# A change to a kernel

A Trainium2 kernel in Tile. Each change is traced through the code before it is run; then its result is given, and at the end why.

## The inputs

From the reference program:

~~~python
kernel_name = 'mk_sandwich_d2_jaxref_r8_b8f403'
~~~

The reference program's inputs, by name, type and shape:

~~~text
L0_attn_x: float32 [4, 1024, 128]
L0_attn_W_in: float32 [512, 128]
L0_attn_conv_w: float32 [256, 1, 3]
L0_attn_conv_b: float32 [256]
L0_attn_W_xproj: float32 [40, 256]
L0_attn_W_dt: float32 [256, 8]
L0_attn_b_dt: float32 [256]
L0_attn_A_log: float32 [256, 16]
L0_attn_D: float32 [256]
L0_attn_W_out: float32 [128, 256]
L0_ffn_gate_w: float32 [8, 128]
L0_ffn_W1: float32 [8, 128, 512]
L0_ffn_b1: float32 [8, 512]
L0_ffn_W2: float32 [8, 512, 128]
L0_ffn_b2: float32 [8, 128]
L0_ffn_sW1: float32 [128, 512]
L0_ffn_sb1: float32 [512]
L0_ffn_sW2: float32 [512, 128]
L0_ffn_sb2: float32 [128]
L1_attn_Wq: float32 [128, 512]
L1_attn_Wkv: float32 [128, 1024]
L1_attn_Wout: float32 [512, 128]
L1_attn_lambda_q1: float32 [32]
L1_attn_lambda_k1: float32 [32]
L1_attn_lambda_q2: float32 [32]
L1_attn_lambda_k2: float32 [32]
L1_attn_gamma: float32 [64]
L1_ffn_ln1_w: float32 [128]
L1_ffn_ln1_b: float32 [128]
L1_ffn_ln2_w: float32 [128]
L1_ffn_ln2_b: float32 [128]
L1_ffn_smha_sim: float32 [128, 8]
L1_ffn_smha_gates: float32 [8]
L1_ffn_q_proj: float32 [8, 128, 128]
L1_ffn_k_proj: float32 [8, 128, 128]
L1_ffn_v_proj: float32 [8, 128, 128]
L1_ffn_o_proj: float32 [8, 128, 128]
L1_ffn_moe_sim: float32 [128, 8]
L1_ffn_moe_gates: float32 [8]
L1_ffn_w1: float32 [8, 128, 128]
L1_ffn_w2: float32 [8, 128, 128]
~~~

## The kernel

This version passes the check below.

~~~python
import math
from contextlib import ExitStack
import concourse.bass as bass
import concourse.tile as tile
from concourse import mybir
from concourse._compat import with_exitstack
from concourse.masks import make_causal_mask, make_identity
F32 = mybir.dt.float32
AF = mybir.ActivationFunctionType
ALU = mybir.AluOpType
AX = mybir.AxisListType
PSUM = bass.MemoryType.PSUM
DRAM = bass.MemoryType.DRAM
P = 128
B, T, C = 4, 1024, 128
NB = T // P
HALF = 512
LN_EPS = 1e-5
NS, DTR, DE = 16, 8, 256
NPROJ = DTR + 2 * NS
E, FF = 8, 512
NK = FF // P
H, HD = 8, 32
LAMBDA_INIT = 0.8 - 0.6 * math.exp(-0.3 * 1)
RMS_EPS = 1e-8
V_CW, V_CB, V_BDT, V_D, V_A = 0, 3, 4, 5, 6
NV = V_A + NS
def bc(ap, shape):
    return ap.unsqueeze(len(shape) - 1).to_broadcast(shape)
@with_exitstack
def model_kernel(ctx: ExitStack, tc: tile.TileContext, a: dict, out: bass.AP, phases: int = 4):
    nc = tc.nc
    const = ctx.enter_context(tc.tile_pool(name="const", bufs=1))
    small = ctx.enter_context(tc.tile_pool(name="small", bufs=3))
    x_d = a["x"].rearrange("b (n p) c -> b p n c", p=P)
    out_d = out.rearrange("b (n p) c -> b p n c", p=P)
    xs = [const.tile([P, NB, C], F32, name=f"x{b}") for b in range(B)]
    nc.sync.dma_start(xs[0], x_d[0])
    wa = tc.alloc_tile_pool(name="wa", bufs=1, side="right")
    def load(pool, name, shape, src, eng):
        t = pool.tile(shape, F32, name=name)
        eng.dma_start(t, src)
        return t
    vec = load(wa, "vec", [P, 2, NV], a["vec"].rearrange("(h p) v -> p h v", p=P), nc.scalar)
    w_in = load(wa, "w_in", [P, 2 * DE * 1], a["w_in"][:, 0 : 2 * DE], nc.scalar)
    w_x = load(wa, "w_x", [P, 2, NPROJ], a["w_x"].rearrange("(h p) r -> p h r", p=P), nc.scalar)
    w_dt = load(wa, "w_dt", [DTR, DE], a["w_dt"], nc.scalar)
    w_o = load(wa, "w_o", [P, 2, C], a["w_o"].rearrange("(h p) c -> p h c", p=P), nc.scalar)
    for b in range(1, B):
        nc.sync.dma_start(xs[b], x_d[b])
    gate_w = load(wa, "gate_w", [P, E], a["gate_w"], nc.sync)
    b1 = load(wa, "b1", [P, (E + 1) * NK], a["b1"], nc.sync)
    b2 = load(wa, "b2", [E + 1, C], a["b2"], nc.sync)
    w1 = wa.tile([P, E + 1, FF], F32, name="w1")
    w2 = wa.tile([P, E + 1, NK, C], F32, name="w2")
    nc.sync.dma_start(w1[:, 0:E, :], a["w1"].rearrange("e c f -> c e f"))
    nc.sync.dma_start(w1[:, E, :], a["sw1"])
    nc.sync.dma_start(w2[:, 0:E, :, :], a["w2"].rearrange("e (k p) c -> p e k c", p=P))
    nc.sync.dma_start(w2[:, E, :, :], a["sw2"].rearrange("(k p) c -> p k c", p=P))
    ident = const.tile([P, P], F32, name="ident")
    make_identity(nc, ident)
    eps = const.tile([P, 1], F32, name="eps")
    nc.vector.memset(eps, LN_EPS)
    before = const.tile([P, E, E], F32, name="before")
    nc.vector.memset(before, 0.0)
    for e in range(1, E):
        nc.vector.memset(before[:, e, 0:e], 1.0)
    sel = const.tile([E + 1, E, P], F32, name="sel")
    nc.vector.tensor_copy(sel, bc(ident[0 : E + 1, 0:E], [E + 1, E, P]))
    def ln_stats(src, n):
        st = small.tile([P, NB, 6], F32, name="ln_st")
        mv = small.tile([P, NB, 2], F32, name="ln_mv")
        for i in range(n):
            nc.vector.bn_stats(st[:, i, :], src[:, i, :])
            nc.vector.bn_aggr(mv[:, i, :], st[:, i, :])
        sd = small.tile([P, NB], F32, name="ln_sd")
        nc.scalar.activation(sd[:, 0:n], mv[:, 0:n, 1], AF.Sqrt, bias=eps)
        rs = small.tile([P, NB], F32, name="ln_rs")
        nc.vector.reciprocal(rs[:, 0:n], sd[:, 0:n])
        return mv, rs
    def layernorm(dst, src, n):
        mv, rs = ln_stats(src, n)
        for i in range(n):
            nc.vector.tensor_scalar(
                dst[:, i, :], src[:, i, :], mv[:, i, 0:1], rs[:, i : i + 1], ALU.subtract, ALU.mult
            )
    def add_layernorm(dst, src, n, pool):
        y = pool.tile([P, n, C], F32, name="ln_y")
        layernorm(y, src, n)
        nc.vector.tensor_tensor(dst, dst, y, ALU.add)
    def transpose_blocks(dst, src, n, pool, tag):
        for g in range(0, n, 4):
            ps = pool.tile([P, HALF], F32, name="tr_ps", tag=tag)
            m = min(4, n - g)
            for i in range(m):
                nc.tensor.transpose(ps[:, i * P : (i + 1) * P], src[:, g + i, :], ident)
            nc.scalar.copy(dst[:, g * P : (g + m) * P], ps[:, 0 : m * P])
    def top2(dst, v, n, pool):
        shape = [P, n, E, E]
        other = v.unsqueeze(2).to_broadcast(shape)
        own = v.unsqueeze(3).to_broadcast(shape)
        gt = pool.tile(shape, F32, name="t2_gt")
        eq = pool.tile(shape, F32, name="t2_eq")
        nc.vector.tensor_tensor(gt, other, own, ALU.is_gt)
        nc.vector.tensor_tensor(eq, other, own, ALU.is_equal)
        nc.vector.tensor_tensor(eq, eq, before.unsqueeze(1).to_broadcast(shape), ALU.mult)
        nc.vector.tensor_tensor(gt, gt, eq, ALU.add)
        rank = pool.tile([P, n, E], F32, name="t2_rank")
        nc.vector.tensor_reduce(rank, gt, AX.X, ALU.add)
        nc.vector.tensor_single_scalar(dst, rank, 2.0, ALU.is_lt)
    def normalized(dst, w, n, pool):
        s = pool.tile([P, n], F32, name="nm_s")
        nc.vector.tensor_reduce(s, w, AX.X, ALU.add)
        r = pool.tile([P, n], F32, name="nm_r")
        nc.vector.reciprocal(r, s)
        nc.vector.tensor_tensor(dst, w, bc(r, [P, n, E]), ALU.mult)
    with ExitStack() as ph:
        p1 = ph.enter_context(tc.tile_pool(name="m1", bufs=1))
        p2 = ph.enter_context(tc.tile_pool(name="m2", bufs=2))
        ps = ph.enter_context(tc.tile_pool(name="m_ps", bufs=4, space=PSUM))
        ps_y = ph.enter_context(tc.tile_pool(name="m_psy", bufs=1, space=PSUM))
        dr = ph.enter_context(tc.tile_pool(name="m_dram", bufs=2, space=DRAM))
        neg_a = wa.tile([P, 2, NS], F32, name="neg_a")
        nc.scalar.activation(neg_a, vec[:, :, V_A : V_A + NS], AF.Exp)
        nc.vector.tensor_scalar_mul(neg_a, neg_a, -1.0)
        for b in range(B):
            xn = p1.tile([P, NB, C], F32, name="m_xn")
            layernorm(xn, xs[b], NB)
            xnT = p1.tile([P, T], F32, name="m_xnT")
            transpose_blocks(xnT, xn, NB, ps, "mps")
            u = p1.tile([P, 2, T + 2], F32, name="m_u")
            nc.gpsimd.memset(u[:, :, 0:1], 0.0)
            nc.gpsimd.memset(u[:, :, T + 1 : T + 2], 0.0)
            zs = p2.tile([P, 2, T], F32, name="m_zs")
            for j in range(4):
                for h in range(2):
                    cols = slice(h * HALF, (h + 1) * HALF)
                    pp = ps.tile([P, HALF], F32, name="m_pp", tag="mps")
                    nc.tensor.matmul(pp, w_in[:, j * P : (j + 1) * P], xnT[:, cols], start=True, stop=True)
                    if j < 2:
                        nc.vector.tensor_copy(u[:, j, 1 + h * HALF : 1 + (h + 1) * HALF], pp)
                    else:
                        nc.scalar.activation(zs[:, j - 2, cols], pp, AF.Silu)
            uc = p2.tile([P, 2, T], F32, name="m_uc")
            for j in range(2):
                cv = p2.tile([P, T], F32, name="m_cv", tag="m_tmp")
                nc.vector.tensor_scalar_mul(cv, u[:, j, 0:T], vec[:, j, V_CW : V_CW + 1])
                for k in range(1, 3):
                    nc.vector.scalar_tensor_tensor(
                        cv, u[:, j, k : k + T], vec[:, j, V_CW + k : V_CW + k + 1], cv, ALU.mult, ALU.add
                    )
                nc.scalar.activation(uc[:, j, :], cv, AF.Silu, bias=vec[:, j, V_CB : V_CB + 1])
            proj = p1.tile([NPROJ, T], F32, name="m_proj")
            for h in range(2):
                cols = slice(h * HALF, (h + 1) * HALF)
                pp = ps.tile([P, HALF], F32, name="m_pp", tag="mps")
                for j in range(2):
                    nc.tensor.matmul(pp[0:NPROJ, :], w_x[:, j, :], uc[:, j, cols], start=j == 0, stop=j == 1)
                nc.scalar.copy(proj[:, cols], pp[0:NPROJ, :])
            bc_d = dr.tile([NPROJ, T], F32, name="m_bcd")
            nc.sync.dma_start(bc_d, proj)
            delta = p2.tile([P, 2, T], F32, name="m_delta")
            du = p2.tile([P, 2, T], F32, name="m_du")
            for j in range(2):
                ex = p2.tile([P, T], F32, name="m_ex", tag="m_tmp")
                lg = p2.tile([P, T], F32, name="m_lg", tag="m_lg", bufs=1)
                bdt = vec[:, j, V_BDT : V_BDT + 1]
                for h in range(2):
                    cols = slice(h * HALF, (h + 1) * HALF)
                    pp = ps.tile([P, HALF], F32, name="m_pp", tag="mps")
                    nc.tensor.matmul(pp, w_dt[:, j * P : (j + 1) * P], proj[0:DTR, cols], start=True, stop=True)
                    nc.scalar.activation(ex[:, cols], pp, AF.Abs, bias=bdt)
                    nc.vector.tensor_scalar(delta[:, j, cols], pp, bdt, 0.0, ALU.add, ALU.max)
                nc.scalar.activation(ex, ex, AF.Exp, scale=-1.0)
                nc.scalar.activation(lg, ex, AF.Ln, bias=1.0)
                nc.vector.tensor_tensor(delta[:, j, :], delta[:, j, :], lg, ALU.add)
                nc.vector.tensor_scalar(lg, ex, 1.0, -1.0, ALU.add, ALU.add)
                nc.vector.tensor_tensor(ex, ex, lg, ALU.subtract)
                nc.vector.tensor_tensor(delta[:, j, :], delta[:, j, :], ex, ALU.add)
                nc.vector.tensor_tensor(du[:, j, :], delta[:, j, :], uc[:, j, :], ALU.mult)
            y_ps = [ps_y.tile([P, T], F32, name=f"m_y{j}") for j in range(2)]
            for n in range(NS):
                bt = p2.tile([P, T], F32, name="m_bt")
                nc.sync.dma_start(bt, bc_d[DTR + n, :].partition_broadcast(P))
                ct = p2.tile([P, T], F32, name="m_ct")
                nc.sync.dma_start(ct, bc_d[DTR + NS + n, :].partition_broadcast(P))
                for j in range(2):
                    da = p2.tile([P, T], F32, name="m_da")
                    nc.scalar.activation(da, delta[:, j, :], AF.Exp, scale=neg_a[:, j, n : n + 1])
                    hb = p2.tile([P, T], F32, name="m_hb")
                    nc.vector.tensor_tensor(hb, du[:, j, :], bt, ALU.mult)
                    hh = p2.tile([P, T], F32, name="m_hh")
                    nc.vector.tensor_tensor_scan(hh, da, hb, 0.0, ALU.mult, ALU.add)
                    nc.vector.tensor_tensor(hb, hh, ct, ALU.mult)
                    for h in range(2):
                        cols = slice(h * HALF, (h + 1) * HALF)
                        nc.tensor.matmul(y_ps[j][:, cols], ident, hb[:, cols], start=n == 0, stop=n == NS - 1)
            y = uc
            for j in range(2):
                nc.vector.scalar_tensor_tensor(
                    y[:, j, :], uc[:, j, :], vec[:, j, V_D : V_D + 1], y_ps[j], ALU.mult, ALU.add
                )
                nc.vector.tensor_tensor(y[:, j, :], y[:, j, :], zs[:, j, :], ALU.mult)
            for g in range(2):
                po = ps.tile([P, 4, C], F32, name="m_po", tag="mps")
                for i in range(4):
                    t0 = (g * 4 + i) * P
                    for j in range(2):
                        nc.tensor.matmul(po[:, i, :], y[:, j, t0 : t0 + P], w_o[:, j, :], start=j == 0, stop=j == 1)
                add_layernorm(xs[b][:, g * 4 : g * 4 + 4, :], po, 4, small)
    wb = ctx.enter_context(tc.tile_pool(name="wb", bufs=1, reuse_waits="tile"))
    w_q = load(wb, "w_q", [P, 2 * H * HD], a["w_q"], nc.sync)
    w_kv = load(wb, "w_kv", [P, 4 * H * HD], a["w_kv"], nc.sync)
    w_out = load(wb, "w_out", [P, 4, C], a["w_out"].rearrange("(k p) c -> p k c", p=P), nc.sync)
    lams = load(wb, "lams", [P, 4, HD], a["lams"].partition_broadcast(P).rearrange("p (k d) -> p k d", k=4), nc.sync)
    gam = load(wb, "gam", [P, 1], a["gam"].unsqueeze(1), nc.sync)
    lnw = load(wb, "lnw", [P, 4, C], a["lnw"].partition_broadcast(P).rearrange("p (k d) -> p k d", k=4), nc.sync)
    sims = load(wb, "sims", [P, 2 * E], a["sims"], nc.sync)
    gates = load(wb, "gates", [P, 2 * E], a["gates"].partition_broadcast(P), nc.sync)
    ew = {}
    for nm in ("q_proj", "k_proj", "v_proj", "o_proj", "e_w1", "e_w2"):
        ew[nm] = load(wb, nm, [P, E, P], a[nm].rearrange("e c h -> c e h"), nc.sync)
    def expert_bcast(combT, e, cols, pool, tag):
        k = combT.shape[0]
        bp = pool.tile([P, HALF], F32, name="eb_ps", tag=tag)
        nc.tensor.matmul(bp, sel[0:k, e, :], combT[:, cols], start=True, stop=True)
        return bp
    def comb_transpose(dst, src, k, pool, tag):
        for g in range(2):
            tp = pool.tile([P, HALF], F32, name="ct_ps", tag=tag)
            for i in range(4):
                nc.tensor.transpose(tp[0:k, i * P : (i + 1) * P], src[:, g * 4 + i, :], ident)
            nc.scalar.copy(dst[:, g * HALF : (g + 1) * HALF], tp[0:k, :])
    with ExitStack() as ph:
        p1 = ph.enter_context(tc.tile_pool(name="f1", bufs=1))
        p2 = ph.enter_context(tc.tile_pool(name="f2", bufs=2))
        p3 = ph.enter_context(tc.tile_pool(name="f3", bufs=3))
        ps_h = ph.enter_context(tc.tile_pool(name="f_psh", bufs=3, space=PSUM))
        ps_b = ph.enter_context(tc.tile_pool(name="f_psb", bufs=2, space=PSUM))
        ps_y = ph.enter_context(tc.tile_pool(name="f_psy", bufs=2, space=PSUM))
        ps_t = ph.enter_context(tc.tile_pool(name="f_pst", bufs=1, space=PSUM))
        for b in range(B if phases > 1 else 0):
            xn = p2.tile([P, NB, C], F32, name="f_xn")
            layernorm(xn, xs[b], NB)
            xnT = p2.tile([P, T], F32, name="f_xnT")
            transpose_blocks(xnT, xn, NB, ps_t, "fpt")
            lg = ps_t.tile([P, NB, E], F32, name="f_lg", tag="fpt")
            for i in range(NB):
                nc.tensor.matmul(lg[:, i, :], xnT[:, i * P : (i + 1) * P], gate_w, start=True, stop=True)
            mx = p1.tile([P, NB], F32, name="f_mx")
            nc.vector.tensor_reduce(mx, lg, AX.X, ALU.max)
            pr = p1.tile([P, NB, E], F32, name="f_pr")
            nc.vector.tensor_tensor(pr, lg, bc(mx, [P, NB, E]), ALU.subtract)
            nc.scalar.activation(pr, pr, AF.Exp)
            s2 = p1.tile([P, NB, E], F32, name="f_s2")
            top2(s2, pr, NB, p1)
            nc.vector.tensor_tensor(pr, pr, s2, ALU.mult)
            comb = p1.tile([P, NB, E + 1], F32, name="f_comb")
            nc.vector.memset(comb[:, :, E : E + 1], 1.0)
            normalized(comb[:, :, 0:E], pr, NB, p1)
            combT = p2.tile([E + 1, T], F32, name="f_combT")
            comb_transpose(combT, comb, E + 1, ps_t, "fpt")
            for h in range(2):
                cols = slice(h * HALF, (h + 1) * HALF)
                yp = ps_y.tile([P, HALF], F32, name="f_yp")
                nc.tensor.matmul(yp, b2, combT[:, cols], start=True, stop=False)
                def up(e):
                    ht = p3.tile([P, NK, HALF], F32, name="f_ht")
                    for k in range(NK):
                        hp = ps_h.tile([P, HALF], F32, name="f_hp")
                        nc.tensor.matmul(hp, w1[:, e, k * P : (k + 1) * P], xnT[:, cols], start=True, stop=True)
                        i = e * NK + k
                        nc.scalar.activation(ht[:, k, :], hp, AF.Gelu, bias=b1[:, i : i + 1])
                    if e < E:
                        bp = expert_bcast(combT, e, cols, ps_b, "fpb")
                        nc.vector.tensor_tensor(ht, ht, bp.unsqueeze(1).to_broadcast([P, NK, HALF]), ALU.mult)
                    return ht
                ht = up(0)
                for e in range(E + 1):
                    nxt = up(e + 1) if e < E else None
                    for k in range(NK):
                        nc.tensor.matmul(
                            yp, w2[:, e, k, :], ht[:, k, :], start=False, stop=e == E and k == NK - 1
                        )
                    ht = nxt
                yT = p2.tile([P, 4, P], F32, name="f_yT")
                nc.vector.tensor_copy(yT.rearrange("p a c -> p (a c)"), yp)
                tp = ps_t.tile([P, 4, C], F32, name="f_tp", tag="fpt")
                for i in range(4):
                    nc.tensor.transpose(tp[:, i, :], yT[:, i, :], ident)
                add_layernorm(xs[b][:, h * 4 : h * 4 + 4, :], tp, 4, small)
    wa.release()
    with ExitStack() as ph:
        p1 = ph.enter_context(tc.tile_pool(name="d1", bufs=1))
        p2 = ph.enter_context(tc.tile_pool(name="d2", bufs=2))
        ps_s = ph.enter_context(tc.tile_pool(name="d_pss", bufs=3, space=PSUM))
        ps_t = ph.enter_context(tc.tile_pool(name="d_pst", bufs=1, space=PSUM))
        ps_v = ph.enter_context(tc.tile_pool(name="d_psv", bufs=1, space=PSUM))
        lm = p1.tile([P, 2, HD], F32, name="d_lm")
        nc.vector.tensor_tensor(lm, lams[:, 0:4:2, :], lams[:, 1:4:2, :], ALU.mult)
        le = p1.tile([P, 2], F32, name="d_le")
        nc.vector.tensor_reduce(le, lm, AX.X, ALU.add)
        nc.scalar.activation(le, le, AF.Exp)
        nlam = p1.tile([P, 1], F32, name="d_nlam")
        nc.vector.tensor_tensor(nlam, le[:, 1:2], le[:, 0:1], ALU.subtract)
        nc.vector.tensor_scalar_add(nlam, nlam, -LAMBDA_INIT)
        rows = p1.tile([P, 4], F32, name="d_rows")
        nc.vector.memset(rows, 0.0)
        for r in range(4):
            nc.vector.memset(rows[r * HD : (r + 1) * HD, r : r + 1], 1.0)
        for k in range(4):
            nc.vector.tensor_scalar(w_out[:, k, :], w_out[:, k, :], gam, 1.0 - LAMBDA_INIT, ALU.mult, ALU.mult)
        for b in range(B if phases > 2 else 0):
            xn = p1.tile([P, NB, C], F32, name="d_xn")
            layernorm(xn, xs[b], NB)
            xnT = p1.tile([P, T], F32, name="d_xnT")
            transpose_blocks(xnT, xn, NB, ps_v, "dpv")
            qT = p1.tile([P, 4, T], F32, name="d_qT")
            kT = p1.tile([P, 4, T], F32, name="d_kT")
            for j in range(4):
                for h in range(2):
                    cols = slice(h * HALF, (h + 1) * HALF)
                    for dst, w, sc in ((qT, w_q, HD**-0.5), (kT, w_kv, 1.0)):
                        pp = ps_v.tile([P, HALF], F32, name="d_pp", tag="dpv")
                        nc.tensor.matmul(pp, w[:, j * P : (j + 1) * P], xnT[:, cols], start=True, stop=True)
                        nc.vector.tensor_scalar_mul(dst[:, j, cols], pp, sc)
            v = p1.tile([P, NB, 2 * H * HD], F32, name="d_v")
            for i in range(NB):
                pp = ps_v.tile([P, HALF], F32, name="d_pp", tag="dpv")
                nc.tensor.matmul(pp, xnT[:, i * P : (i + 1) * P], w_kv[:, 2 * H * HD :], start=True, stop=True)
                nc.scalar.copy(v[:, i, :], pp)
            oT = p1.tile([P, 4, T], F32, name="d_oT")
            r12 = p1.tile([P, NB, H, 2], F32, name="d_r12")
            def head_queries(h):
                qz = []
                for s in range(2):
                    j, r = (2 * h + s) // 4, (2 * h + s) % 4
                    t = p2.tile([P, T], F32, name="d_qz", bufs=4)
                    nc.scalar.mul(t, qT[:, j, :], rows[:, r : r + 1])
                    qz.append(t)
                return qz
            def scores(h, qb, qz):
                pe, se = [], small.tile([P, 2], F32, name="d_se", bufs=6)
                for s in range(2):
                    sp = ps_s.tile([P, T], F32, name="d_sp")
                    for c in range(2):
                        cols = slice(c * HALF, (c + 1) * HALF)
                        nc.tensor.matmul(
                            sp[:, cols],
                            qz[s][:, qb * P : (qb + 1) * P],
                            kT[:, h // 2, cols],
                            start=True,
                            stop=True,
                        )
                    m = small.tile([P, 1], F32, name="d_m", bufs=6)
                    nc.vector.tensor_reduce(m, sp, AX.X, ALU.max, negate=True)
                    pt = p2.tile([P, T], F32, name=f"d_pt{s}", tag=f"d_pt{s}", bufs=3 - s)
                    nc.scalar.activation(pt, sp, AF.Exp, bias=m, accum_out=se[:, s : s + 1])
                    pe.append(pt)
                rr = r12[:, qb, h, :]
                nc.vector.reciprocal(rr, se)
                cf = small.tile([P, 1], F32, name="d_cf", bufs=6)
                nc.vector.tensor_scalar(cf, rr[:, 1:2], se[:, 0:1], nlam, ALU.mult, ALU.mult)
                nc.vector.scalar_tensor_tensor(pe[0], pe[1], cf, pe[0], ALU.mult, ALU.add)
                return pe[0]
            def values(h, qb, pw, wT):
                qi = qb % 4
                for c in range(2):
                    tp = ps_t.tile([P, 4, P], F32, name="d_tp")
                    for i in range(4):
                        kb = c * 4 + i
                        nc.tensor.transpose(tp[:, i, :], pw[:, kb * P : (kb + 1) * P], ident)
                    nc.scalar.copy(wT[:, c * 4 : c * 4 + 4, qi * P : (qi + 1) * P], tp)
                if qi < 3:
                    return
                o0 = h % 2 * 64
                op = ps_v.tile([P, HALF], F32, name="d_op", tag="dpv")
                for kb in range(NB):
                    nc.tensor.matmul(
                        op[o0 : o0 + 64, :],
                        v[:, kb, h * 64 : (h + 1) * 64],
                        wT[:, kb, :],
                        start=kb == 0,
                        stop=kb == NB - 1,
                    )
                q0 = (qb - 3) * P
                nc.vector.tensor_copy(oT[o0 : o0 + 64, h // 2, q0 : q0 + HALF], op[o0 : o0 + 64, :])
            wait, wT = None, None
            for h in range(H):
                qz = head_queries(h)
                for qb in range(NB):
                    pw = scores(h, qb, qz)
                    if wait is not None:
                        values(*wait)
                    if qb % 4 == 0:
                        wT = p2.tile([P, NB, HALF], F32, name="d_wT")
                    wait = (h, qb, pw, wT)
            values(*wait)
            at = qT.rearrange("p j t -> p (j t)").rearrange("p (n h d) -> p n h d", h=H, d=2 * HD)
            ss = p1.tile([P, NB, H], F32, name="d_ss")
            for i in range(NB):
                tp = ps_v.tile([P, H, 2 * HD], F32, name="d_tp2", tag="dpv")
                for j in range(4):
                    nc.tensor.transpose(tp[:, 2 * j : 2 * j + 2, :].rearrange("p a c -> p (a c)"), oT[:, j, i * P : (i + 1) * P], ident)
                nc.vector.tensor_tensor(at[:, i, :, :], tp, bc(r12[:, i, :, 0], [P, H, 2 * HD]), ALU.mult)
                sq = p2.tile([P, H, 2 * HD], F32, name="d_sq", tag="d_pt1")
                nc.scalar.activation(sq, at[:, i, :, :], AF.Square)
                nc.vector.tensor_reduce(ss[:, i, :], sq, AX.X, ALU.add)
            nc.scalar.activation(ss, ss, AF.Sqrt, scale=1.0 / (2 * HD))
            nc.vector.tensor_scalar_add(ss, ss, RMS_EPS)
            rn = p1.tile([P, NB, H], F32, name="d_rn")
            nc.vector.reciprocal(rn, ss)
            aT = oT
            for i in range(NB):
                nc.vector.tensor_tensor(at[:, i, :, :], at[:, i, :, :], bc(rn[:, i, :], [P, H, 2 * HD]), ALU.mult)
                tp = ps_v.tile([P, 4, P], F32, name="d_tp3", tag="dpv")
                for j in range(4):
                    nc.tensor.transpose(tp[:, j, :], at[:, i, 2 * j : 2 * j + 2, :].rearrange("p a c -> p (a c)"), ident)
                nc.scalar.copy(aT[:, :, i * P : (i + 1) * P], tp)
            for g in range(2):
                po = ps_v.tile([P, 4, C], F32, name="d_po", tag="dpv")
                for i in range(4):
                    t0 = (g * 4 + i) * P
                    for j in range(4):
                        nc.tensor.matmul(po[:, i, :], aT[:, j, t0 : t0 + P], w_out[:, j, :], start=j == 0, stop=j == 3)
                add_layernorm(xs[b][:, g * 4 : g * 4 + 4, :], po, 4, small)
    with ExitStack() as ph:
        p1 = ph.enter_context(tc.tile_pool(name="r1", bufs=1))
        p2 = ph.enter_context(tc.tile_pool(name="r2", bufs=2))
        ps = ph.enter_context(tc.tile_pool(name="r_ps", bufs=4, space=PSUM))
        ps_2 = ph.enter_context(tc.tile_pool(name="r_ps2", bufs=2, space=PSUM))
        causal = p1.tile([P, P], F32, name="causal")
        make_causal_mask(nc, causal, mask_val=-3.0e38)
        ones = p1.tile([P, P], F32, name="ones")
        nc.vector.memset(ones, 1.0)
        sq = p1.tile([P, 2 * E], F32, name="r_sq")
        nc.vector.tensor_tensor(sq, sims, sims, ALU.mult)
        cs = ps.tile([P, 2 * E], F32, name="r_cs", tag="rps")
        nc.tensor.matmul(cs, ones, sq, start=True, stop=True)
        nc.scalar.activation(sq, cs, AF.Sqrt)
        nc.vector.tensor_scalar_max(sq, sq, 1e-12)
        rq = p1.tile([P, 2 * E], F32, name="r_rq")
        nc.vector.reciprocal(rq, sq)
        simn = p1.tile([P, 2 * E], F32, name="r_simn")
        nc.vector.tensor_tensor(simn, sims, rq, ALU.mult)
        nc.scalar.activation(gates, gates, AF.Sigmoid)
        def affine(t, k):
            for o, op in ((0, ALU.mult), (1, ALU.add)):
                w = lnw[:, k + o, :].unsqueeze(1).to_broadcast([P, NB, C])
                nc.vector.tensor_tensor(t, t, w, op)
        def gating(rw, nT, n, k):
            sq = p2.tile([P, NB, C], F32, name="g_sq", tag="r_big")
            nc.scalar.activation(sq, n, AF.Square)
            nn = p1.tile([P, NB], F32, name="g_nn")
            nc.vector.tensor_reduce(nn, sq, AX.X, ALU.add)
            nc.scalar.activation(nn, nn, AF.Sqrt)
            nc.vector.tensor_scalar_max(nn, nn, 1e-12)
            rn = p1.tile([P, NB], F32, name="g_rn")
            nc.vector.reciprocal(rn, nn)
            lp = ps.tile([P, NB, E], F32, name="g_lp", tag="rps")
            for i in range(NB):
                nc.tensor.matmul(lp[:, i, :], nT[:, i * P : (i + 1) * P], simn[:, k * E : (k + 1) * E], start=True, stop=True)
            l = p1.tile([P, NB, E], F32, name="g_l")
            nc.vector.tensor_tensor(l, lp, bc(rn, [P, NB, E]), ALU.mult)
            nc.vector.tensor_tensor(l, l, gates[:, k * E : (k + 1) * E].unsqueeze(1).to_broadcast([P, NB, E]), ALU.subtract)
            on = p1.tile([P, NB, E], F32, name="g_on")
            nc.vector.tensor_single_scalar(on, l, 0.0, ALU.is_gt)
            no = p1.tile([P, NB], F32, name="g_no")
            nc.vector.tensor_reduce(no, on, AX.X, ALU.max)
            nc.vector.tensor_single_scalar(no, no, 0.0, ALU.is_equal)
            t2 = p1.tile([P, NB, E], F32, name="g_t2")
            top2(t2, l, NB, p1)
            nc.vector.tensor_tensor(t2, t2, bc(no, [P, NB, E]), ALU.mult)
            nc.vector.tensor_tensor(on, on, t2, ALU.max)
            nc.vector.tensor_scalar_max(l, l, 0.0)
            nc.scalar.activation(l, l, AF.Exp)
            nc.vector.tensor_tensor(l, l, on, ALU.mult)
            normalized(rw, l, NB, p1)
        SC = P**-0.5
        for b in range(B if phases > 3 else 0):
            xin = p1.tile([P, NB, C], F32, name="r_xin", bufs=2)
            layernorm(xin, xs[b], NB)
            n1 = p1.tile([P, NB, C], F32, name="r_n", bufs=2)
            layernorm(n1, xin, NB)
            affine(n1, 0)
            nT = p1.tile([P, T], F32, name="r_nT", bufs=2)
            transpose_blocks(nT, n1, NB, ps, "rps")
            rw = p1.tile([P, NB, E], F32, name="r_rw", bufs=2)
            gating(rw, nT, n1, 0)
            def scaled_T(dst, src, i):
                sc = p2.tile([P, E, C], F32, name="r_sc", tag="r_big")
                nc.vector.tensor_tensor(
                    sc, src.unsqueeze(1).to_broadcast([P, E, C]), bc(rw[:, i, :], [P, E, C]), ALU.mult
                )
                tp = ps_2.tile([P, E, P], F32, name="r_tp", tag="rps2")
                for e in range(E):
                    nc.tensor.transpose(tp[:, e, :], sc[:, e, :], ident)
                nc.scalar.copy(dst, tp)
            nsT = p1.tile([P, E, T], F32, name="r_nsT")
            for i in range(NB):
                scaled_T(nsT[:, :, i * P : (i + 1) * P], n1[:, i, :], i)
            qkv = {}
            for nm in ("q_proj", "k_proj", "v_proj"):
                t = p1.tile([P, T], F32, name=f"r_{nm}")
                for h in range(2):
                    cols = slice(h * HALF, (h + 1) * HALF)
                    pp = ps.tile([P, HALF], F32, name="r_pp", tag="rps")
                    for e in range(E):
                        nc.tensor.matmul(pp, ew[nm][:, e, :], nsT[:, e, cols], start=e == 0, stop=e == E - 1)
                    nc.vector.tensor_copy(t[:, cols], pp)
                qkv[nm] = t
            q, k = qkv["q_proj"], qkv["k_proj"]
            v = p1.tile([P, NB * P], F32, name="r_v", bufs=2)
            transpose_blocks(v, qkv["v_proj"].rearrange("p (n c) -> p n c", c=P), NB, ps, "rps")
            hs = p1.tile([P, NB, C], F32, name="r_hs", bufs=2)
            for qb in range(NB):
                nk = (qb + 1) * P
                sp = ps_2.tile([P, T], F32, name="r_sp", tag="rps2")
                for c in range(0, nk, HALF):
                    cols = slice(c, min(c + HALF, nk))
                    nc.tensor.matmul(sp[:, cols], q[:, qb * P : nk], k[:, cols], start=True, stop=True)
                nc.vector.tensor_tensor(sp[:, qb * P : nk], sp[:, qb * P : nk], causal, ALU.add)
                m = small.tile([P, 1], F32, name="r_m")
                nc.vector.tensor_reduce(m, sp[:, 0:nk], AX.X, ALU.max)
                nc.vector.tensor_scalar_mul(m, m, -SC)
                pt = p2.tile([P, T], F32, name="r_pt")
                se = small.tile([P, 1], F32, name="r_se")
                nc.scalar.activation(pt[:, 0:nk], sp[:, 0:nk], AF.Exp, bias=m, scale=SC, accum_out=se)
                ri = small.tile([P, 1], F32, name="r_ri")
                nc.vector.reciprocal(ri, se)
                tp = ps_2.tile([P, T], F32, name="r_tp", tag="rps2")
                for kb in range(qb + 1):
                    nc.tensor.transpose(tp[:, kb * P : (kb + 1) * P], pt[:, kb * P : (kb + 1) * P], ident)
                pT = p2.tile([P, T], F32, name="r_pT")
                nc.scalar.copy(pT[:, 0:nk], tp[:, 0:nk])
                op = ps.tile([P, P], F32, name="r_op", tag="rps")
                for kb in range(qb + 1):
                    kc = slice(kb * P, (kb + 1) * P)
                    nc.tensor.matmul(op, pT[:, kc], v[:, kc], start=kb == 0, stop=kb == qb)
                at = p2.tile([P, P], F32, name="r_at")
                nc.vector.tensor_scalar_mul(at, op, ri)
                asT = p2.tile([P, E, P], F32, name="r_asT")
                scaled_T(asT, at, qb)
                po = ps.tile([P, C], F32, name="r_po", tag="rps")
                for e in range(E):
                    nc.tensor.matmul(po, asT[:, e, :], ew["o_proj"][:, e, :], start=e == 0, stop=e == E - 1)
                nc.vector.tensor_tensor(hs[:, qb, :], po, xin[:, qb, :], ALU.add)
            n2 = p1.tile([P, NB, C], F32, name="r_n", bufs=2)
            layernorm(n2, hs, NB)
            affine(n2, 2)
            nT = p1.tile([P, T], F32, name="r_nT", bufs=2)
            transpose_blocks(nT, n2, NB, ps, "rps")
            rw2 = p1.tile([P, NB, E], F32, name="r_rw2", bufs=2)
            gating(rw2, nT, n2, 1)
            rT = p1.tile([E, T], F32, name="r_rT", bufs=2)
            comb_transpose(rT, rw2, E, ps, "rps")
            for h in range(2):
                cols = slice(h * HALF, (h + 1) * HALF)
                yp = ps_2.tile([P, HALF], F32, name="r_yp", tag="rps2")
                def up(e):
                    ip = ps.tile([P, HALF], F32, name="r_ip", tag="rps")
                    nc.tensor.matmul(ip, ew["e_w1"][:, e, :], nT[:, cols], start=True, stop=True)
                    it = p2.tile([P, HALF], F32, name="r_it", bufs=3)
                    nc.scalar.activation(it, ip, AF.Gelu)
                    bp = expert_bcast(rT, e, cols, ps, "rps")
                    nc.vector.tensor_tensor(it, it, bp, ALU.mult)
                    return it
                it = up(0)
                for e in range(E):
                    nxt = up(e + 1) if e < E - 1 else None
                    nc.tensor.matmul(yp, ew["e_w2"][:, e, :], it, start=e == 0, stop=e == E - 1)
                    it = nxt
                yT = p2.tile([P, 4, P], F32, name="r_yT")
                nc.vector.tensor_copy(yT.rearrange("p a c -> p (a c)"), yp)
                tp = ps.tile([P, 4, C], F32, name="r_tp2", tag="rps")
                for i in range(4):
                    nc.tensor.transpose(tp[:, i, :], yT[:, i, :], ident)
                blk = slice(h * 4, h * 4 + 4)
                nc.vector.tensor_tensor(hs[:, blk, :], hs[:, blk, :], tp, ALU.add)
                add_layernorm(xs[b][:, blk, :], hs[:, blk, :], 4, small)
                nc.sync.dma_start(out_d[b, :, blk, :], xs[b][:, blk, :])
        if phases < 4:
            for b in range(B):
                nc.sync.dma_start(out_d[b], xs[b])
def kernel(**inputs):
    import numpy as np
    import concourse.bacc as bacc
    from concourse.bass_utils import run_bass_kernel_spmd as run
    def L0(n):
        return np.asarray(inputs["L0_" + n])
    def L1(n):
        return np.asarray(inputs["L1_" + n])
    w_x = L0("attn_W_xproj")
    nb = 2 * NS
    arrays = {
        "x": L0("attn_x"),
        "w_in": L0("attn_W_in").T,
        "vec": np.concatenate(
            [
                L0("attn_conv_w")[:, 0, :],
                L0("attn_conv_b")[:, None],
                L0("attn_b_dt")[:, None],
                L0("attn_D")[:, None],
                L0("attn_A_log"),
            ],
            axis=1,
        ),
        "w_x": np.concatenate([w_x[nb:], w_x[:nb]], axis=0).T,
        "w_dt": L0("attn_W_dt").T,
        "w_o": L0("attn_W_out").T,
        "gate_w": L0("ffn_gate_w").T,
        "w1": L0("ffn_W1"),
        "sw1": L0("ffn_sW1"),
        "b1": np.concatenate([L0("ffn_b1"), L0("ffn_sb1")[None]], axis=0).reshape(-1, P).T,
        "w2": L0("ffn_W2"),
        "sw2": L0("ffn_sW2"),
        "b2": np.concatenate([L0("ffn_b2"), L0("ffn_sb2")[None]], axis=0),
        "w_q": L1("attn_Wq"),
        "w_kv": L1("attn_Wkv"),
        "w_out": L1("attn_Wout"),
        "lams": np.concatenate([L1("attn_lambda_" + n) for n in ("q1", "k1", "q2", "k2")]),
        "gam": np.concatenate([L1("attn_gamma")] * 2),
        "lnw": np.concatenate([L1("ffn_" + n) for n in ("ln1_w", "ln1_b", "ln2_w", "ln2_b")]),
        "sims": np.concatenate([L1("ffn_smha_sim"), L1("ffn_moe_sim")], axis=1),
        "gates": np.concatenate([L1("ffn_smha_gates"), L1("ffn_moe_gates")]),
        "q_proj": L1("ffn_q_proj"),
        "k_proj": L1("ffn_k_proj"),
        "v_proj": L1("ffn_v_proj"),
        "o_proj": L1("ffn_o_proj"),
        "e_w1": L1("ffn_w1"),
        "e_w2": L1("ffn_w2"),
    }
    arrays = {n: np.ascontiguousarray(v) for n, v in arrays.items()}
    nc = bacc.Bacc("TRN2", target_bir_lowering=False, num_devices=1)
    args = {
        n: nc.dram_tensor(f"in_{n}_dram", v.shape, mybir.dt.from_np(v.dtype), kind="ExternalInput").ap()
        for n, v in arrays.items()
    }
    res = nc.dram_tensor("out_dram", (B, T, C), F32, kind="ExternalOutput").ap()
    with tile.TileContext(nc) as tc:
        model_kernel(tc, args, res)
    r = run(nc, [{f"in_{n}_dram": v for n, v in arrays.items()}], core_ids=[0])
    return r.results[0]["out_dram"]
~~~

## The check

Each version is built for the chip and then run in the instruction-level simulator with its race detector on. The run must end, and the outputs must be finite and agree with the reference within bounds. A version can fail by a data race, a semaphore race, a deadlock, NaN or inf, wrong values, a read of memory that it has not written, or a refusal by the build. The simulator fills memory that was never written with NaN and refuses most reads of bytes that still belong to an earlier tile. Tile gives a tile its slot at its first write; tiles of one tag take their slots in the order in which the code first writes them, while other ready work may be reordered; a deadlock over slots is found when the kernel is built. The race detector takes semaphore waits and drains, with what follows from them, as order. Queue order serves between TensorE's matmuls and transposes, except in the row-tile case below; on another engine it does not order a compute instruction's write after an earlier compute instruction's read, whatever the distance. It also counts as data races, when nothing orders them, two engines on one PSUM bank and 32-partition quadrant, reads included; two matmuls from different row tiles of one tiling mode into one bank and quadrant; and two Pool instructions in which different Q7 cores both read or both write the same 16 partitions, the cores being counted from each operand's start partition. A wait on an engine's compute instruction covers its earlier compute instructions. Most reads of SBUF or PSUM bytes last written under another tensor's name are refused, padding included.

## Change 1, to the kernel above

~~~diff
--- before.py
+++ after.py
@@ -477,7 +477,7 @@
             nc.vector.tensor_tensor(l, l, on, ALU.mult)
             normalized(rw, l, NB, p1)
         SC = P**-0.5
-        for b in range(B if phases > 3 else 0):
+        def batch(b):
             xin = p1.tile([P, NB, C], F32, name="r_xin", bufs=2)
             layernorm(xin, xs[b], NB)
             n1 = p1.tile([P, NB, C], F32, name="r_n", bufs=2)
@@ -487,6 +487,7 @@
             transpose_blocks(nT, n1, NB, ps, "rps")
             rw = p1.tile([P, NB, E], F32, name="r_rw", bufs=2)
             gating(rw, nT, n1, 0)
+            yield
             def scaled_T(dst, src, i):
                 sc = p2.tile([P, E, C], F32, name="r_sc", tag="r_big")
                 nc.vector.tensor_tensor(
@@ -499,9 +500,11 @@
             nsT = p1.tile([P, E, T], F32, name="r_nsT")
             for i in range(NB):
                 scaled_T(nsT[:, :, i * P : (i + 1) * P], n1[:, i, :], i)
+                if i % 4 == 3:
+                    yield
             qkv = {}
             for nm in ("q_proj", "k_proj", "v_proj"):
-                t = p1.tile([P, T], F32, name=f"r_{nm}")
+                t = p1.tile([P, T], F32, name=f"r_{nm}", bufs=1 if nm == "v_proj" else 2)
                 for h in range(2):
                     cols = slice(h * HALF, (h + 1) * HALF)
                     pp = ps.tile([P, HALF], F32, name="r_pp", tag="rps")
@@ -509,10 +512,11 @@
                         nc.tensor.matmul(pp, ew[nm][:, e, :], nsT[:, e, cols], start=e == 0, stop=e == E - 1)
                     nc.vector.tensor_copy(t[:, cols], pp)
                 qkv[nm] = t
+                yield
             q, k = qkv["q_proj"], qkv["k_proj"]
             v = p1.tile([P, NB * P], F32, name="r_v", bufs=2)
             transpose_blocks(v, qkv["v_proj"].rearrange("p (n c) -> p n c", c=P), NB, ps, "rps")
-            hs = p1.tile([P, NB, C], F32, name="r_hs", bufs=2)
+            hs = xin
             for qb in range(NB):
                 nk = (qb + 1) * P
                 sp = ps_2.tile([P, T], F32, name="r_sp", tag="rps2")
@@ -545,6 +549,7 @@
                 for e in range(E):
                     nc.tensor.matmul(po, asT[:, e, :], ew["o_proj"][:, e, :], start=e == 0, stop=e == E - 1)
                 nc.vector.tensor_tensor(hs[:, qb, :], po, xin[:, qb, :], ALU.add)
+                yield
             n2 = p1.tile([P, NB, C], F32, name="r_n", bufs=2)
             layernorm(n2, hs, NB)
             affine(n2, 2)
@@ -554,6 +559,7 @@
             gating(rw2, nT, n2, 1)
             rT = p1.tile([E, T], F32, name="r_rT", bufs=2)
             comb_transpose(rT, rw2, E, ps, "rps")
+            yield
             for h in range(2):
                 cols = slice(h * HALF, (h + 1) * HALF)
                 yp = ps_2.tile([P, HALF], F32, name="r_yp", tag="rps2")
@@ -570,6 +576,8 @@
                     nxt = up(e + 1) if e < E - 1 else None
                     nc.tensor.matmul(yp, ew["e_w2"][:, e, :], it, start=e == 0, stop=e == E - 1)
                     it = nxt
+                    if e % 4 == 3:
+                        yield
                 yT = p2.tile([P, 4, P], F32, name="r_yT")
                 nc.vector.tensor_copy(yT.rearrange("p a c -> p (a c)"), yp)
                 tp = ps.tile([P, 4, C], F32, name="r_tp2", tag="rps")
@@ -579,6 +587,17 @@
                 nc.vector.tensor_tensor(hs[:, blk, :], hs[:, blk, :], tp, ALU.add)
                 add_layernorm(xs[b][:, blk, :], hs[:, blk, :], 4, small)
                 nc.sync.dma_start(out_d[b, :, blk, :], xs[b][:, blk, :])
+        AHEAD = 7
+        live, b = [], 0
+        last = B if phases > 3 else 0
+        while live or b < last:
+            if b < last and (not live or live[-1][1] >= AHEAD):
+                live.append([batch(b), 0])
+                b += 1
+            for g in list(live):
+                g[1] += 1
+                if next(g[0], g) is g:
+                    live.remove(g)
         if phases < 4:
             for b in range(B):
                 nc.sync.dma_start(out_d[b], xs[b])
~~~

### Trace

1. The diff, hunk by hunk.
- The batch loop of the last phase becomes the generator `batch(b)`; yields follow `gating`, each fourth `scaled_T`, each projection, each `qb`, `comb_transpose`, and each fourth expert.
- `r_q_proj` and `r_k_proj` go to `bufs=2`; `r_v_proj` stays at 1.
- `hs = xin`: tag `r_hs` (2 slots) is removed, and the residual add runs in place.
- A driver interleaves the generators with `AHEAD = 7`. This changes the trace order for the tags `r_xin`, `r_n`, `r_nT`, `r_rw`, `r_nsT`, `r_v`, `r_rw2`, `r_rT`, `r_big`, `g_*`, and PSUM `rps` (4 slots) and `rps2` (2 slots).

2. Segments of one batch, numbered by `next` call.
- S1: xin, n1, first nT, rw.
- S2, S3: nsT written; reads n1 and rw.
- S4 to S6: q, k, v projections; read nsT.
- S7: v and qb=0. S8 to S14: qb=1..7; read q, k, v, xin, and rw through `scaled_T(asT, at, qb)`.
- S15: n2, second nT, rw2, rT.
- S16: h=0, e=0..3. S17: e=4..7. S18: tail of h=0, then h=1, e=0..3. S19: e=4..7. S20: tail of h=1, generator ends.

3. The driver. Round 1 appends batch 0 and runs S1, count 1. After round 7 the count is 7, so round 8 appends batch 1. Batch b runs Sk in round 7b+k, the older batch first within a round. Batch 1 spans rounds 8 to 27, batch 2 rounds 15 to 34, batch 3 rounds 22 to 41. Three batches are live in rounds 15 to 20, 22 to 27 and part of the next overlap. `next(g[0], g) is g` is true only at exhaustion, since a bare yield returns None. All four batches run S20 and both output DMAs.

4. Does `r_xin` at `bufs=2` hold three live batches? As `hs`, xin0 lives from round 1 to its last read, `add_layernorm(xs[b][:, blk, :], hs[:, blk, :], 4, small)` in S20, round 20. xin1 lives from round 8 to round 27. Batch 2 runs S1 in round 15: `layernorm(xin, xs[b], NB)` writes xin2, the third tile of a two-slot tag. xin2 gets a slot only when xin0 is released, after batch 0's S18 and S20, which are traced later. That alone is a wait and not yet a cycle, because other ready work may be reordered. The question becomes whether batch 0's S16 to S20 depend on something behind xin2.

5. Shared tags between batch 2's S1 and batch 0's S16. Round 15 traces S15 of batch 0, S8 of batch 1, then S1 of batch 2. In that S1, `transpose_blocks(nT, n1, NB, ps, "rps")` first writes a `tr_ps` tile of tag `rps` with `nc.tensor.transpose(..., src[:, g + i, :], ident)`. The source is n1 of batch 2, made by `layernorm(n1, xin, NB)` from xin2. Round 16 opens with batch 0's `up(0)`, where `ip = ps.tile([P, HALF], F32, name="r_ip", tag="rps")` is written by a matmul. Tiles of one tag are first written in the order the code writes them, so `r_ip` of round 16 comes after `tr_ps` of round 15.

6. The cycle, link by link.
- The first write of xin2 waits for the release of xin0; xin1 is held until round 27.
- The release of xin0 waits for `nc.vector.tensor_tensor(hs[:, blk, :], hs[:, blk, :], tp, ALU.add)` in S18 and S20 of batch 0.
- That `tp` comes from `yT`, which comes from `yp`, accumulated from `it`, which comes from `ip`.
- The first write of `ip` (tag `rps`) follows the first write of batch 2's `tr_ps`.
- `tr_ps` needs n1 of batch 2, which needs xin2.
Each link is a data dependence, a slot release or the per-tag order, so no schedule opens it. Freeing xin1 instead fails the same way, since batch 1's segments from round 16 on also take `rps` tiles (`r_op`, `r_po`).

7. Does `r_nT` close a second cycle? It has two tiles per batch in two slots. The first nT of batch 0 dies in round 1 and that of batch 1 in round 8. The second nT of batch 0 lives over rounds 15 to 18 or 19, read by `up`. The first nT of batch 2 takes the other slot in round 15 and dies there. In round 22 the second nT of batch 1 and the first of batch 3 need two slots, and batch 0's was released by round 18. Two suffice.

8. `r_n`: n1 lives S1 to S3, n2 only in S15. In round 15, n2 of batch 0 and n1 of batch 2 are live, and n1 of batch 1 died in round 10. Two slots hold them.

9. `r_rw` lives S1 to S14. rw0 ends in round 14 and rw2 of batch 2's first gating begins in round 15, beside batch 1's. The count stays at two.

10. Single-slot tags. nsT0 covers rounds 2 to 6 and nsT1 starts in round 9. `r_v_proj` lives S6 to S7, rounds 6 to 7 and then 13 to 14. The `g_*`, `t2_*` and `nm_*` tiles live inside one `gating` call, which has no yield. q lives S4 to S14: q0 rounds 4 to 14, q1 rounds 11 to 21, q2 from 18, which `bufs=2` covers. v follows the same pattern from S7.

11. `rps2`, two slots of two banks. `yp` is held across yields: batch 0 holds one slot in rounds 16 to 20. In round 16, batch 1's S9 uses `sp`, then `tp`, then the `tp` of `scaled_T`, one after another in the other slot. `sp` is last read by the Exp before `tp` is written, so they pass in turn. Batch 1's `yp` starts in round 23, after batch 0 has ended. The four `rps` slots carry only `bp`/`ip` pairs consumed inside `up`; no PSUM tile of that tag crosses a yield. `r_it` (3 slots) does cross, but only one batch is in S16 to S19 at a time.

12. Values of `hs = xin`. `tensor_tensor(hs[:, qb, :], po, xin[:, qb, :], ALU.add)` reads and writes the same block once, with one PSUM input. The other reader of xin, `layernorm(n1, xin, NB)`, ran in S1. Closures bind each generator's own `rw`, `nT`, `rT` and `cols`, so the numbers would be the same.

13. Space. Two more 4 KiB slots for q and k are added, and the two 4 KiB slots of `r_hs` are removed: net zero bytes per partition. PSUM stays at 4 + 2×2 = 8 banks.

14. Weighing. The in-place add, the space and every tag except `r_xin` close on their lifetimes. `r_xin` needs three slots in rounds 15 to 20 and has two, and the `rps` order ties batch 0's remaining work behind batch 2's start. This holds on every schedule, and a deadlock over slots is found when the kernel is built, before any race or value check. The forecast is a deadlock at build.

Verdict before the run: it deadlocks (chance of passing: 4 in 100).

### Result

The version deadlocked.

~~~text
DeadlockException: Deadlock detected!
Tile r_xin_15709 (needed by I-15732, InstTensorScalarPtr from kernel.py::84) is waiting for a slot of tag 'r_xin' (without tag= or offset=, a tile's tag is its name) of pool 'r1' (bufs=2); all of that tag's slots are held by r_xin_14530, r_xin_14912.
If the tiles on a line above must be live at the same time, raise bufs= for their tag or give some of them another tag.
  line 659, in kernel: with tile.TileContext(nc) as tc:
~~~

## Trying a fix

Steps 4 to 6 found it: r_xin_15709 is xin2, and the two bufs=2 holders are xin0 and xin1. Batch 2 must start after round 20. A third slot adds 4 KiB to about 205.6 of 208 KiB; `AHEAD = 10` adds none.

~~~diff
--- before.py
+++ after.py
@@ -588,5 +588,5 @@
                 add_layernorm(xs[b][:, blk, :], hs[:, blk, :], 4, small)
                 nc.sync.dma_start(out_d[b, :, blk, :], xs[b][:, blk, :])
-        AHEAD = 7
+        AHEAD = 10
         live, b = [], 0
         last = B if phases > 3 else 0
~~~

Batch b now runs Sk in round 10b+k. Batch 0 ends in round 20 and batch 2 starts in 21, so two `r_xin` tiles suffice; 9 would miss by two rounds. q0 and q1 share round 14 in two slots, nsT0 ends in 6 before nsT1 in 12, and `yp` leaves one `rps2` slot for attention. Bytes are unchanged. The remaining risk is a race that the deadlock hid, since the build had not got past it. Chance of passing: 90 in 100.

The patched version passed the check.

The run confirms that the build now orders all the instructions and that the check passes; the patched version was not run on a chip. The patch cures the fault: at most two batches are live. It gives up the overlap of batch 2 with batch 0 and of batch 3 with batch 1. The space total for a third slot, and the forecast that 9 is too small, were counted and not run. No other place needs mending.

## Why change 1 failed

In the passing kernel `r_xin` was last read in the `qb` loop and batches were traced one after another, so two slots sufficed. The change removed both protections: `hs = xin` keeps the tile live to the last `add_layernorm`, and the driver starts later batches before that.

The rule, from the builder's stated ordering, is that a slot is freed only after its last accessor and that tiles of one tag are first written in code order. The message prints the blocked tile, not the link through `rps`.

On a chip. The build stops while the instructions are being ordered, so no program exists and nothing reaches a chip.

The trace in hindsight. Steps 4 to 6 decided it and hold. Step 3 is false in "and part of the next overlap": three batches are live only in rounds 15 to 20 and 22 to 27, since no fifth batch starts. Step 7 is false in "batch 0's was released by round 18": `up(5)` to `up(7)` of h=1 still read that `nT` in S19, round 19; its count of two holds. Step 11 is false in saying that the `rps` slots carry only `bp`/`ip` pairs: `tr_ps`, `g_lp`, `r_pp`, `r_op`, `r_po`, `ct_ps` and `r_tp2` share the tag, though none crosses a yield. The lifetimes that steps 7 to 11 count under `AHEAD = 7` are not run. The patched version keeps `hs = xin`, which supports step 12.

To carry over. When loop bodies are interleaved as generators, or an alias such as `hs = xin` lengthens a tile's life, count per round the live tiles of each tag against `bufs`. Where the count exceeds it, check whether the holder's remaining work must come after work that needs the waiting tile, through data, through another slot, or, as here, because a tile of a shared tag is first written later in the code.
